# A change to a kernel

A Trainium2 kernel in raw Bass. Each change is traced through the code before it is run; then its result is given, and at the end why.

## The inputs

The reference program's inputs, by name, type and shape:

~~~text
x: float32 [8, 256, 256]
ctx_1024: float32 [8, 256, 256]
mask_Bx1x1xS2_ik0: int32 [8, 1, 1, 256]
L0_attn_w_qkv: float32 [256, 768]
L0_attn_w_out: float32 [256, 256]
L0_attn_bandha_gate: float32 [16, 8]
L0_xattn_Wq: float32 [256, 256]
L0_xattn_bq: float32 [256]
L0_xattn_Wk: float32 [256, 256]
L0_xattn_bk: float32 [256]
L0_xattn_Wv: float32 [256, 256]
L0_xattn_bv: float32 [256]
L0_xattn_Wo: float32 [256, 256]
L0_xattn_bo: float32 [256]
L0_ffn_Wr: float32 [256, 8]
L0_ffn_W1: float32 [8, 256, 1024]
L0_ffn_W2: float32 [8, 1024, 256]
~~~

## The kernel

This version passes the check below. Parts that the changes do not touch are left out, as marked.

~~~python
from contextlib import ExitStack
import concourse.bass as bass
from concourse import mybir
F32 = mybir.dt.float32
BF16 = mybir.dt.bfloat16
F16 = mybir.dt.float16
I32 = mybir.dt.int32
ALU = mybir.AluOpType
ACT = mybir.ActivationFunctionType
X = mybir.AxisListType.X
PMAX = bass.bass_isa.ReduceOp.max
P = 128
B, S, D = 8, 256, 256
H, HD = 16, 16
KT = D // P
TT = S // P
E, F = 8, 1024
FT = F // P
EPS = 1e-5
CAUSAL_FILL = -1e30
MASKED_SCORE = -1e9
TOP = 2
NT = B * TT
TILE = 256
NTILE = (B * S * TOP + E * (TILE - 1)) // TILE
ROOM = B * S + TILE
Q_PARTS = (0, 0, 0, 1, 1, 2)
K_PARTS = (0, 1, 2, 0, 1, 0)
assert len(K_PARTS) == len(Q_PARTS)
STACK = HD * len(Q_PARTS)
PLACES = len(Q_PARTS)
G = P // HD
PRODUCTS = ((0, 1), (1, 0), (0, 0))
X_SCALE = 8.0
W_SCALE = 8.0
LEAST = 2.0 ** -100
EXPONENT = 0x7F800000
TWO_ONES = 1.0 + 0x3F80 / 2 ** 23
MASK_ROWS = 3
MAX_ROWS = 3
# ... lines 41 to 47 stand in the diff
NORM = (9, 10)
VALUES = (9, 9)
C_KEYS = 1
C_KEYS_SPLIT = 5
C_TOKENS_T = 11
C_QUERIES = 12
A_QUERIES = 2
A_KEYS = 4
X2_T = 12
LOGITS = 13
RANKS = 17
def wait(eng, sem, value):
    if value <= 0:
        return
    eng.wait_ge(sem, value)
class Steps:
    def __init__(self, eng, sem, per_batch, batch):
        self.eng, self.sem, self.count, self.end = eng, sem, batch * per_batch, per_batch
        self.n = 0
    def link(self, instruction):
        self.n += 1
        assert self.n <= self.end
        instruction.then_inc(self.sem, 1)
        wait(self.eng, self.sem, self.count + self.n)
    def done(self):
        assert self.n == self.end
class Router:
    def __init__(self, nc, ctx):
        def sb(n, shape, dt):
            return ctx.enter_context(nc.sbuf_tensor(n, shape, dt))
        self.pool_tick = ctx.enter_context(nc.semaphore("pool_tick"))
        self.x2 = sb("x2", [P, NT, D], F32)
        self.pick = sb("pick", [P, TOP, NT, E], F32)
        self.wk = sb("wk", [P, TOP, NT], F32)
        self.place = sb("place", [P, NT, E], F32)
        self.run = sb("run", [P, E], F32)
        self.zeros = sb("zeros", [P, D], F32)
        self.unscale = sb("unscale", [P, E, 2], F32)
        self.parts_d = nc.dram_tensor("expert_parts", (E, 2, P, 2, KT * F), F16, kind="Internal").ap()
        self.below = sb("below", [P, E, E], F32)
        self.rows = sb("rows", [P, B * S // TILE], F32)
        self.tile_no = sb("tile_no", [P, NTILE], F32)
        self.tiles = sb("tiles", [P, E], F32)
        self.first = sb("first", [P, E], F32)
        self.behind = sb("behind", [P, E], F32)
        self.rest = sb("rest", [P, E], I32)
        self.owner = sb("owner", [P, NTILE], I32)
        self.source = sb("source", [P, NTILE], I32)
        self.room_i = sb("room_i", [P, E], I32)
        self.room = sb("room", [P, E], F32)
        self.ys_d = nc.dram_tensor("sorted_y", (NTILE * TILE, D), F32, kind="Internal").ap()
        self.xs_d = nc.dram_tensor("sorted_x", (E * ROOM + TILE, D), F32, kind="Internal").ap()
class Stream:
    def __init__(self, nc, ctx, name, cross):
        def sb(n, shape, dt):
            return ctx.enter_context(nc.sbuf_tensor(f"{name}_{n}", shape, dt))
# ... lines 104 to 178 left out
        if cross:
            self.kv_full = sem("kv_full")
            self.kv_evac = sem("kv_evac")
            self.keep_in = sem("keep_in")
            self.keep_done = sem("keep_done")
            self.bq = sb("bq", [P, KT], F32)
            self.bk = sb("bk", [P, KT], F32)
            self.bv = sb("bv", [P, D], F32)
            self.bo = sb("bo", [P, D], F32)
            self.keep_i = sb("keep_i", [P, S], I32)
            self.keep = self.keep_i[:].bitcast(F32)
        self.mask_rows = MASK_ROWS if cross else 0
        self.max_k = STACK + self.mask_rows
        self.st_k = self.max_k + MAX_ROWS
        self.pp = ctx.enter_context(nc.psum_tensor(f"{name}_pp", [P, 512], F32))
    def order(self, b):
        return min(2 * b + 2, B + b) if self.cross else max(0, 2 * b - 1)
    def head(self, b, h):
        return H * self.order(b) + h
    def through(self, b):
        return 0 if b < 0 else H * (self.order(b) + 1)
def decoder_layer(nc, x, ctx_in, mask, w_q1, w_k1, w_v1, w_o1, gate_raw, wqT, bq, wkT, bk, wvT, bv, woT, bo,
                  w_r, w_1, w_2, out):
    with ExitStack() as outer:
        R = Router(nc, outer)
        with ExitStack() as ctx:
            attention(nc, ctx, R, x, ctx_in, mask, w_q1, w_k1, w_v1, w_o1, gate_raw, wqT, bq, wkT, bk, wvT, bv,
                      woT, bo, w_r, w_1, w_2)
        with ExitStack() as ctx:
            experts(nc, ctx, R, out)
def attention(nc, ctx, R, x, ctx_in, mask, w_q1, w_k1, w_v1, w_o1, gate_raw, wqT, bq, wkT, bk, wvT, bv,
              woT, bo, w_r, w_1, w_2):
    def sb(n, shape, dt):
        return ctx.enter_context(nc.sbuf_tensor(n, shape, dt))
    def sem(n):
        return ctx.enter_context(nc.semaphore(n))
    A = Stream(nc, ctx, "self", False)
    C = Stream(nc, ctx, "cross", True)
    identf = sb("identf", [P, P], F32)
    identb = sb("identb", [P, P], BF16)
    tri_qk = sb("tri_qk", [P, P], BF16)
    tri_kq = sb("tri_kq", [P, P], BF16)
    gate = sb("gate", [P, KT, S], F32)
    more = sb("more", [P, E, B * S // TILE], F32)
    before = sb("before", [P, E, E], F32)
    passed = sb("passed", [P, NTILE, E], F32)
    skipped = sb("skipped", [P, NTILE, E], F32)
    owner_f = sb("owner_f", [P, NTILE], F32)
    start = sb("start", [P, NTILE], F32)
    some = sb("some", [P, NTILE], F32)
    source_f = sb("source_f", [P, NTILE], F32)
    rows_i = sb("rows_i", [P, B * S // TILE], I32)
# ... lines 231 to 238 stand in the diff
    raw = parts[:].rearrange("p s n -> p (s n)").bitcast(F32).rearrange("p (m k n) -> p m k n", m=4, k=KT)
    upper = sb("upper", [P, P], BF16)
    all_ones = sb("all_ones", [P, P], BF16)
    lgm = sb("lgm", [P, TT], F32)
    lgs = sb("lgs", [P, TT, E], F32)
    g = sb("g", [P, TT, E], F32)
    gs = sb("gs", [P, TT], F32)
    gt = sb("gt", [P, TT, E, E], F32)
    eq = sb("eq", [P, TT, E, E], F32)
    rank = sb("rank", [P, TT, E], F32)
    chosen = sb("chosen", [P, TT, E], BF16)
    at = sb("at", [P, TT, E], F32)
    pw = sb("pw", [P, TOP, TT, E], F32)
    slot_f = sb("slot_f", [P, TOP, TT], F32)
    slot = sb("slot", [P, TOP, TT], I32)
    wr = sb("wr", [P, KT, E], F32)
    x2T = sb("x2T", [P, KT, S], F32)
    p = sb("p", [P, 2 * FOUR, 2 * S], F32)
    pm = ctx.enter_context(nc.psum_tensor("pm", [P, 2, 512], F32))
    ps = ctx.enter_context(nc.psum_tensor("ps", [P, 2, 512], F32))
    pv = ctx.enter_context(nc.psum_tensor("pv", [P, 2, 512], F32))
    mrow_i = stage[0:B, 0:S].bitcast(I32)
    mrow = stage[0:B, S:2 * S]
    mres = stage[0:B, 2 * S:3 * S]
    mparts = stage[0:B, 3 * S:3 * S + 3 * S // 2].bitcast(BF16).rearrange("b (s t) -> b s t", s=3)
    mparts_d = nc.dram_tensor("mask_parts", (3, B, S), BF16, kind="Internal").ap()
    ident_ready = sem("ident_ready")
    const_ready = sem("const_ready")
    rows_ready = sem("rows_ready")
    dve_chain = sem("dve_chain")
    pool_setup = sem("pool_setup")
    gate_in = sem("gate_in")
    gate_exp = sem("gate_exp")
    gate_ready = sem("gate_ready")
    placed = sem("placed")
    mask_written = sem("mask_written")
    mask_stacked = sem("mask_stacked")
    x2_written = sem("x2_written")
    x2T_full = sem("x2T_full")
    x2T_evac = sem("x2T_evac")
    max_full = sem("max_full")
    max_read = sem("max_read")
    st_full = sem("st_full")
    exp_done = sem("exp_done")
    pv_full = sem("pv_full")
    pv_evac = sem("pv_evac")
    route_chain = sem("route_chain")
    stage_in = sem("stage_in")
    largest_ready = sem("largest_ready")
    largest_all_ready = sem("largest_all_ready")
    scale_chain = sem("scale_chain")
    scale_ready = sem("scale_ready")
    scaled = sem("scaled")
# ... lines 292 to 308 left out
    def has(i, shift):
        return 0 <= i + shift < B
    @block.sync
    def _(sp):
# ... lines 313 to 363 left out
        def iteration(i, odd):
# ... lines 365 to 383 left out
            if has(i, -2):
                b = i - 2
                wait(sp, C.ln_done, b + 1)
                sp.dma_start(x2[:, bass.ds(b * TT, TT)], C.out[:]).then_inc(x2_written, 16)
# ... lines 388 to 390 left out
        sp.wait_ge(rest_ready, 1)
        for e in range(E):
            row = sp.value_load(R.rest[0:1, e:e + 1], min_val=0, max_val=E * ROOM - TILE)
            sp.dma_start(R.xs_d[bass.ds(row, TILE)].rearrange("(n p) d -> p n d", p=P),
                         R.zeros[:].unsqueeze(1).to_broadcast((P, TILE // P, D))).then_inc(mask_written, 16)
        sp.wait_ge(x2_written, 16 * B)
        sp.wait_ge(mask_written, 16 * (3 + E))
        sp.wait_ge(parts_written, 16 * 2 * E)
    @block.gpsimd
    def _(pool):
        setup = Steps(pool, pool_setup, 100, 0)
        setup.link(pool.memset(identf[:], 0.0))
        setup.link(pool.affine_select(out=identf[:], in_=identf[:], compare_op=ALU.not_equal, fill=1.0, base=0,
                                      pattern=[[-1, P]], channel_multiplier=1))
        pool.drain().then_inc(ident_ready, 1)
        for m in (identb, tri_qk, tri_kq):
            setup.link(pool.memset(m[:], 0.0))
        setup.link(pool.affine_select(out=identb[:], in_=identb[:], compare_op=ALU.not_equal, fill=1.0, base=0,
                                      pattern=[[-1, P]], channel_multiplier=1))
        setup.link(pool.affine_select(out=tri_qk[:], in_=tri_qk[:], compare_op=ALU.is_ge, fill=CAUSAL_FILL,
                                      base=0, pattern=[[-1, P]], channel_multiplier=1))
        setup.link(pool.affine_select(out=tri_kq[:], in_=tri_kq[:], compare_op=ALU.is_ge, fill=CAUSAL_FILL,
                                      base=0, pattern=[[1, P]], channel_multiplier=-1))
        setup.link(pool.memset(zeros[:], 0.0))
        setup.link(pool.memset(R.run[:], 0.0))
        setup.link(pool.memset(below[:], 1.0))
        setup.link(pool.affine_select(out=below[:], in_=below[:], compare_op=ALU.is_gt, fill=0.0, base=0,
                                      pattern=[[1, E], [-1, E]], channel_multiplier=0))
        setup.link(pool.memset(all_ones[:], 1.0))
        setup.link(pool.affine_select(out=upper[:], in_=all_ones[:], compare_op=ALU.is_gt, fill=0.0, base=0,
                                      pattern=[[1, P]], channel_multiplier=-1))
        setup.link(pool.iota(rows_i[:], pattern=[[TILE, B * S // TILE]], base=0, channel_multiplier=0))
        setup.link(pool.tensor_copy(R.rows[:], rows_i[:]))
        setup.link(pool.iota(tile_no_i[:], pattern=[[1, NTILE]], base=0, channel_multiplier=0))
        setup.link(pool.tensor_copy(R.tile_no[:], tile_no_i[:]))
        setup.link(pool.iota(R.room_i[:], pattern=[[ROOM, E]], base=0, channel_multiplier=0))
        setup.link(pool.tensor_copy(R.room[:], R.room_i[:]))
        pool.drain().then_inc(const_ready, 1)
        setup.link(pool.memset(C.v[:], 1.0))
        setup.link(pool.memset(C.qs[STACK:P].bitcast(F32), TWO_ONES))
        setup.link(pool.memset(C.ks[STACK:P].bitcast(F32), TWO_ONES))
        pool.drain().then_inc(const_ready, 1)
        def split_q(T, b):
            wait(pool, T.q_evac, b + 1)
            wait(pool, T.q_stacked, 16 * PLACES * b)
            c = Steps(pool, T.qsplit_chain, 3, b)
            c.link(pool.tensor_copy(T.qp[:, 0], T.qf[:]))
            c.link(pool.tensor_tensor(T.qf[:], T.qf[:], T.qp[:, 0], ALU.subtract))
            c.link(pool.tensor_copy(T.qp[:, 1], T.qf[:]))
            c.done()
# ... lines 441 to 469 stand in the diff
                for k in range(TOP):
                    for t in range(TT):
                        pool.indirect_dma_start(R.xs_d, bass.IndirectOffsetOnAxis(ap=slot[:, k, t:t + 1], axis=0),
                                                C.out[:, t], None).then_inc(scattered, 16)
        schedule(iteration)
        pool.wait_ge(scattered, 16 * TOP * TT * B)
    @block.tensor
    def _(pe):
        pe.wait_ge(ident_ready, 1)
        def transpose(T, src, dst_full):
            for k in range(KT):
                for t in range(TT):
                    o = (k * TT + t) * P
                    last = pe.transpose(T.pp[:, o:o + P], src[:, t, k * P:(k + 1) * P], identf[:])
            last.then_inc(dst_full, 1)
        def features(T, w, rhs, full):
            for m in range(KT):
                for k in range(KT):
                    last = pe.matmul(T.pp[:, m * S:(m + 1) * S], w[:, k, m * P:(m + 1) * P], rhs[:, k, :],
                                     start=(k == 0), stop=(k == KT - 1))
            last.then_inc(full, 1)
        def values(T, b, before, count):
            wait(pe, before, count)
            for t in range(TT):
                o = T.pp[:, t * D:(t + 1) * D]
                for k in range(KT):
                    last = pe.matmul(o, T.cT[:, k, t * P:(t + 1) * P], T.wv[:, k, :],
                                     start=(k == 0), stop=(k == KT - 1))
            last.then_inc(T.v_full, 1)
        def scores_for_max(T, b, par, h):
            if h == 0:
                if T.cross and b == 0:
                    pe.wait_ge(const_ready, 2)
                wait(pe, T.q_stacked, 16 * PLACES * (b + 1))
                wait(pe, T.k_stacked, 16 * PLACES * (b + 1))
                if T.cross:
                    wait(pe, mask_stacked, 16 * (b + 1))
            wait(pe, max_read, T.head(b, h) - 1)
            q, k = T.qs[0:T.max_k, par, h], T.ks[0:T.max_k, par, h]
            bank = pm[:, h % 2]
            if T.cross:
                for t in range(TT):
                    last = pe.matmul(bank[:, t * S:(t + 1) * S], q[:, t * P:(t + 1) * P], k, start=True, stop=True)
            else:
                for t, o in ((0, 0), (1, P)):
                    n = (t + 1) * P
                    pe.matmul(bank[:, o:o + n], q[:, t * P:(t + 1) * P], k[:, 0:n], start=True, stop=False)
                    last = pe.matmul(bank[:, o + n - P:o + n], identb[:], tri_qk[:], start=False, stop=True)
            last.then_inc(max_full, 1)
        def transpose_max(T, b):
# ... lines 520 to 630 left out
        def iteration(i, odd):
            for s in range(H + LAG):
                if has(i, 0) and s < H:
                    scores_for_max(A, i, odd, s)
                if has(i, -2) and s >= LAG:
                    scores(C, i - 2, odd, s - LAG)
                    if s >= LAG + WLAG and (s - LAG - WLAG) % FOUR == FOUR - 1:
                        weigh_four(C, i - 2, (s - LAG - WLAG) // FOUR)
# ... lines 639 to 661 left out
            for s in range(H + LAG):
                if has(i, -1) and s < H:
                    scores_for_max(C, i - 1, 1 - odd, s)
                if has(i, 0) and s >= LAG:
                    scores(A, i, odd, s - LAG)
                    if s >= LAG + WLAG and (s - LAG - WLAG) % FOUR == FOUR - 1:
                        weigh_four(A, i, (s - LAG - WLAG) // FOUR)
# ... lines 669 to 695 left out
                if has(i, -2) and s == H + LAG - 1:
# ... lines 697 to 699 left out
    def _(act):
        nc.scalar.preload_act_table_set("natural_log_exp_and_others")
        act.wait_ge(gate_in, 32)
        act.activation(gate[:], gate[:], ACT.Exp, scale=-1.0).then_inc(gate_exp, 1)
        def place(w, n, factor=1.0):
            act.activation(w[:].rearrange("p k (m n) -> p k m n", m=KT),
                           raw[:, n].rearrange("p k (n m) -> p k m n", m=KT), ACT.Copy, scale=factor).then_inc(placed, 1)
# ... lines 707 to 733 left out
            for t in range(TT):
                last = act.copy(T.v[:, t, :, 0:HD],
                                T.pp[:, t * D:(t + 1) * D].rearrange("p (h d) -> p h d", h=H))
            last.then_inc(T.v_evac, 1)
        def exponentials(T, b, h):
            wait(act, st_full, T.head(b, h) + 1)
            wait(act, pv_full, T.head(b, h) - 2 * FOUR + 1)
            n = 2 * S if T.cross else 2 * S - P
            act.activation(p[:, h % (2 * FOUR), 0:n], ps[:, h % 2, 0:n], ACT.Exp).then_inc(exp_done, 1)
        def evac_weighted(T, b, half):
            wait(act, pv_full, T.head(b, 8 * (half + 1)))
            wait(act, T.weights_full, 2 * b - 1 + half)
            act.copy(T.pvs[:, 2 * half:2 * half + 2], pv[:, half].rearrange("p (g t) -> p g t", g=2))\
               .then_inc(pv_evac, 1)
        def evac_max(T, b):
            wait(act, T.nm_full, b + 1)
            wait(act, T.m_stacked, 16 * b)
            act.copy(T.npT[:], T.pp[:].bitcast(BF16)[0:3 * H, 0:S]).then_inc(T.nm_evac, 1)
        def root(T, b):
            wait(act, T.stats_done, b + 1)
            wait(act, T.rstd_done, b)
            act.activation(T.lnv[:], T.ve[:], ACT.Ln).then_inc(T.ln_taken, 1)
            wait(act, T.ln_taken, b + 1)
            act.activation(T.y0[:], T.lnv[:], ACT.Exp, scale=-0.5).then_inc(T.root_done, 1)
        copy(A.xT[:], pp3(A), A.src_full, 0, A.src_evac)
        act.wait_ge(A.wk_in, 16)
        place(A.wk, 1)
        evac_k(A, 0)
        act.wait_ge(C.wts_in, 16 * 11)
        place(C.wq, 2, D ** -0.5)
        place(C.wk, 3)
        act.activation(C.bq[:], C.bq[:], ACT.Copy, scale=D ** -0.5).then_inc(placed, 1)
        act.wait_ge(placed, 5)
        act.wait_ge(const_ready, 2)
        act.wait_ge(mask_written, 16)
        def end(T, b, s):
            if s == 2:
                evac_weighted(T, b, 1)
            if s == OUT_T[T.cross] + 1:
                copy(T.aT[:], pp3(T), T.aT_full, b, T.aT_evac)
            if s == NORM[T.cross]:
                root(T, b)
        def load_matrix(e, m):
            n = 2 * e + m
            wait(act, low_ready, n)
            src = (w_1, w_2)[m][bass.ds(e, 1)]
            dst = stage[:].rearrange("p (k n) -> p k n", k=(KT, FT)[m])
            act.dma_start(dst, src.rearrange("o (k p) n -> p (o k) n", p=P)).then_inc(stage_in, 16)
        def store_matrix(e, m):
            wait(act, low_ready, 2 * e + m + 1)
            act.dma_start(R.parts_d[bass.ds(e, 1), m].rearrange("o p s n -> p (o s n)"),
# ... lines 785 to 794 stand in the diff
                act.copy(parts[:, 0], stage[:]).then_inc(high_ready, 1)
        def iteration(i, odd):
            for s in range(H + LAG):
                if has(i, -1):
                    b = i - 1
                    if s == 0:
                        copy(C.cT[:], pp3(C), C.kv_full, b, C.kv_evac)
                    high_part(b, 1, s)
                    end(A, b, s)
                    if s == MOVE:
                        store_matrix(b, 1)
                    if s == C_KEYS + 1:
                        evac_k(C, b)
                    if s == C_TOKENS_T + 1:
                        copy(C.xT[:], pp3(C), C.src_full, b, C.src_evac)
                        high_q(C, b)
                if has(i, 0) and s == VALUES[0] + 1:
                    evac_v(A, i)
                if has(i, 0) and s == MOVE:
                    load_matrix(i, 0)
                if has(i, -2) and s == LAG + WLAG + 8:
                    evac_weighted(C, i - 2, 0)
                if has(i, 0) and s == H + 1:
                    evac_max(A, i)
                if has(i, -2) and s >= LAG:
                    exponentials(C, i - 2, s - LAG)
            for s in range(H + LAG):
                if has(i, 1):
                    if s == 1:
                        copy(A.xT[:], pp3(A), A.src_full, i + 1, A.src_evac)
                    if s == A_KEYS + 1:
                        evac_k(A, i + 1)
                if has(i, 0):
                    high_part(i, 0, s)
                    if s == MOVE:
                        store_matrix(i, 0)
                        load_matrix(i, 1)
                if has(i, -2):
                    b = i - 2
                    end(C, b, s)
                    if s == X2_T + 1:
                        wait(act, x2T_full, b + 1)
                        wait(act, logits_full, b)
                        act.copy(x2T[:], pp3(C)).then_inc(x2T_evac, 1)
                    if s == LOGITS + 2:
                        wait(act, logits_read, b + 1)
                        act.activation(g[:], lgs[:], ACT.Exp).then_inc(gate_weights, 1)
                if has(i, 0) and s == LAG + WLAG + 8:
                    evac_weighted(A, i, 0)
                if has(i, -1) and s == H + 1:
                    evac_max(C, i - 1)
                if has(i, 0) and s >= LAG:
                    exponentials(A, i, s - LAG)
        schedule(iteration)
    @block.vector
    def _(dve):
        setup = Steps(dve, dve_chain, 100, 0)
# ... lines 852 to 856 left out
        setup.link(dve.reciprocal(gate[:], gate[:]))
        dve.tensor_scalar(gate[:], gate[:], HD ** -0.5, None, ALU.mult).then_inc(gate_ready, 1)
        dve.wait_ge(gate_ready, 1)
        dve.wait_ge(gate_in, 32)
        setup.link(dve.tensor_scalar(mrow[:], mrow_i[:], 0.0, MASKED_SCORE, ALU.is_equal, ALU.mult))
# ... lines 862 to 866 left out
        def evac_q(T, b):
# ... lines 868 to 874 left out
            else:
                last = dve.tensor_tensor(T.qf[:], T.pp[:].rearrange("p (k t) -> p k t", k=KT), gate[:], ALU.mult)
            last.then_inc(T.q_evac, 1)
        def split_k(T, b):
# ... lines 879 to 884 left out
            c = Steps(dve, T.ksplit_chain, 4 if T.cross else 1, b)
            if T.cross:
                wait(dve, T.keep_done, b + 1)
                c.link(dve.tensor_tensor(T.kf[:], T.kf[:], T.keep.unsqueeze(1).to_broadcast((P, KT, S)),
                                         ALU.mult))
# ... lines 890 to 896 left out
            c.done()
            dve.tensor_tensor(T.kp[:, 2], T.kf[:], T.kp[:, 1], ALU.subtract).then_inc(T.k_split, 1)
        def read_max(T, b, h):
            wait(dve, max_full, T.head(b, h) + 1)
            bank = pm[:, h % 2]
            if T.cross:
                last = dve.tensor_reduce(T.mx[:, :, h], bank.rearrange("p (t k) -> p t k", t=TT), X, ALU.max)
            else:
                last = dve.tensor_reduce(T.mx[:, :, h], bank[:, 0:3 * P].rearrange("p (t k) -> p t k", t=3), X, ALU.max)
            last.then_inc(max_read, 1)
        def split_max(T, b):
            wait(dve, max_read, T.through(b))
            wait(dve, T.nm_full, b)
            c = Steps(dve, T.nm_chain, 4 if T.cross else 5, b)
            if not T.cross:
                c.link(dve.tensor_tensor(T.mx[:, 1], T.mx[:, 1], T.mx[:, 2], ALU.max))
            c.link(dve.tensor_scalar(T.nf[:], T.mx[:, 0:TT], -1.0, None, ALU.mult))
# ... lines 914 to 916 left out
            c.done()
            dve.tensor_tensor(T.np[:, :, 2], T.nr[:], T.np[:, :, 1], ALU.subtract).then_inc(T.nm_split, 1)
        def normalise(T, b, half):
# ... lines 920 to 922 left out
            c = Steps(dve, T.norm_chain, 1, 2 * b + half)
            c.link(dve.reciprocal(T.rec[:], heads[:, :, :, HD]))
            c.done()
            dve.tensor_tensor(T.an[:, :, half * P:(half + 1) * P].rearrange("p t (h c) -> p t h c", c=HD),
                              heads[:, :, :, 0:HD], T.rec[:].unsqueeze(3).to_broadcast((P, TT, H // 2, HD)),
                              ALU.mult).then_inc(T.norm_done, 1)
        def split_q(T, b):
            wait(dve, T.q_evac, b + 1)
            dve.tensor_copy(T.qp[:, 1], T.qf[:]).then_inc(T.qsplit_chain, 1)
            wait(dve, T.qsplit_chain, b + 1)
            dve.tensor_tensor(T.qp[:, 2], T.qf[:], T.qp[:, 1], ALU.subtract).then_inc(T.q_split, 1)
        def split_first(T):
            c = Steps(dve, T.qsplit_chain, 3, 0)
# ... lines 936 to 947 left out
        def residual(T, b):
# ... lines 949 to 954 left out
            c = Steps(dve, T.ln_chain, 6, b)
# ... lines 956 to 960 left out
        def layernorm(T, b, readers):
            wait(dve, T.stats_done, b + 1)
            wait(dve, T.root_done, b + 1)
            c = Steps(dve, T.ln_chain, 6, b)
            c.n = 4
            c.link(dve.tensor_tensor(T.yy[:], T.y0[:], T.y0[:], ALU.mult))
            c.link(dve.scalar_tensor_tensor(T.yy[:], T.yy[:], -0.5, T.ve[:], ALU.mult, ALU.mult))
            c.done()
            dve.scalar_tensor_tensor(T.rstd[:], T.yy[:], 1.5, T.y0[:], ALU.add, ALU.mult).then_inc(T.rstd_done, 1)
# ... lines 970 to 972 left out
            for t in range(TT):
                last = dve.tensor_scalar(T.out[:, t], T.r[:, t], T.mv[:, t, 0:1], T.rstd[:, t:t + 1],
                                         ALU.subtract, ALU.mult)
            last.then_inc(T.ln_done, 1)
        evac_q(A, 0)
        split_first(A)
        split_k(A, 0)
        dve.wait_ge(placed, 5)
        dve.wait_ge(const_ready, 1)
        def route(b, step):
            first = {0: 0, 1: 1, 2: 6, 3: 9, 4: 11}[step]
            c = Steps(dve, route_chain, 15, b)
            c.n = first
            if step == 0:
                wait(dve, logits_full, b + 1)
                l3 = C.pp[:, 0:TT * E].rearrange("p (t e) -> p t e", e=E)
                c.link(dve.tensor_reduce(lgm[:], l3, X, ALU.max))
                dve.tensor_tensor(lgs[:], l3, lgm[:].unsqueeze(2).to_broadcast((P, TT, E)), ALU.subtract)\
                   .then_inc(logits_read, 1)
            if step == 1:
                wait(dve, gate_weights, b + 1)
                c.link(dve.tensor_reduce(gs[:], g[:], X, ALU.add))
                c.link(dve.reciprocal(gs[:], gs[:]))
                c.link(dve.tensor_tensor(g[:], g[:], gs[:].unsqueeze(2).to_broadcast((P, TT, E)), ALU.mult))
                own = g[:].unsqueeze(3).to_broadcast((P, TT, E, E))
                other = g[:].unsqueeze(2).to_broadcast((P, TT, E, E))
                dve.tensor_tensor(gt[:], other, own, ALU.is_gt)
                c.link(dve.tensor_tensor(eq[:], other, own, ALU.is_equal))
                c.link(dve.tensor_tensor(eq[:], eq[:], below[:].unsqueeze(1).to_broadcast((P, TT, E, E)), ALU.mult))
            if step == 2:
                c.link(dve.tensor_tensor(gt[:], gt[:], eq[:], ALU.add))
                c.link(dve.tensor_reduce(rank[:], gt[:], X, ALU.add))
                wait(dve, places_full, b)
                dve.tensor_scalar(chosen[:], rank[:], float(TOP), None, ALU.is_lt).then_inc(chosen_ready, 1)
                for k in range(TOP):
                    last = dve.tensor_scalar(R.pick[:, k, bass.ds(b * TT, TT)], rank[:], float(k), None, ALU.is_equal)
                c.link(last)
            if step == 3:
                wait(dve, places_full, b + 1)
                place = R.place[:, bass.ds(b * TT, TT)]
                c.link(dve.tensor_tensor(place, C.pp[:, 0:TT * E].rearrange("p (t e) -> p t e", e=E),
                                         R.run[:].unsqueeze(1).to_broadcast((P, TT, E)), ALU.add))
                dve.tensor_tensor(R.run[:], R.run[:], C.pp[:, TT * E:(TT + 1) * E], ALU.add).then_inc(places_read, 1)
                c.link(dve.tensor_tensor(at[:], place, R.room[:].unsqueeze(1).to_broadcast((P, TT, E)), ALU.add))
            if step == 4:
                wait(dve, places_read, b + 1)
                for k in range(TOP):
                    last = dve.tensor_tensor(pw[:, k], R.pick[:, k, bass.ds(b * TT, TT)], at[:], ALU.mult)
                c.link(last)
                c.link(dve.tensor_reduce(slot_f[:], pw[:], X, ALU.add))
                wait(dve, scattered, 16 * TOP * TT * b)
                dve.tensor_copy(slot[:], slot_f[:]).then_inc(slot_ready, 1)
                for k in range(TOP):
                    last = dve.tensor_tensor(pw[:, k], R.pick[:, k, bass.ds(b * TT, TT)], g[:], ALU.mult)
                c.link(last)
# ... lines 1028 to 1050 stand in the diff
            if s == WEIGHTED[T.cross] + 1:
                normalise(T, b, 1)
            if s == OUT[T.cross]:
                residual(T, b)
            if s == NORM[T.cross]:
                layernorm(T, b, readers)
        def iteration(i, odd):
            for s in range(H + LAG):
                if has(i, 0) and s < H:
                    read_max(A, i, s)
                if has(i, 0) and s == H - 1:
                    split_max(A, i)
                if has(i, 0):
# ... lines 1064 to 1069 stand in the diff
                        wait(dve, C.k_split, b)
                        dve.tensor_scalar(C.keep, C.keep_i[:], 0.0, None, ALU.not_equal).then_inc(C.keep_done, 1)
                    if s == C_KEYS_SPLIT:
                        split_k(C, b)
                    if s == C_QUERIES:
                        evac_q(C, b)
                        split_q(C, b)
            for s in range(H + LAG):
                if has(i, -1) and s < H:
                    read_max(C, i - 1, s)
                if has(i, -1) and s == H - 1:
                    split_max(C, i - 1)
                if has(i, -2):
                    b = i - 2
                    end(C, b, s, ((x2_written, 16 * b), (x2T_full, b), (scattered, 16 * TOP * TT * b)))
                    if s == LOGITS + 1:
                        route(b, 0)
                    if s in (RANKS, RANKS + 1):
                        route(b, s - RANKS + 1)
                    if s == H + LAG - 1:
                        route(b, 3)
                        route(b, 4)
                if has(i, -1) and s == VALUES[1]:
# ... lines 1093 to 1098 stand in the diff
                    if s == A_KEYS + 1:
                        split_k(A, i + 1)
        schedule(iteration)
        dve.wait_ge(places_read, B)
        def over(table, shape):
            return table.to_broadcast(shape)
        dve.tensor_tensor(R.rest[:], R.run[:], R.room[:], ALU.add).then_inc(rest_ready, 1)
        setup.link(dve.tensor_tensor(more[:], over(R.run[:].unsqueeze(2), (P, E, B * S // TILE)),
                                 over(R.rows[:].unsqueeze(1), (P, E, B * S // TILE)), ALU.is_gt))
        setup.link(dve.tensor_reduce(R.tiles[:], more[:], X, ALU.add))
        setup.link(dve.tensor_tensor(before[:], over(R.tiles[:].unsqueeze(1), (P, E, E)), R.below[:], ALU.mult))
        setup.link(dve.tensor_reduce(R.first[:], before[:], X, ALU.add))
        setup.link(dve.tensor_tensor(R.behind[:], R.first[:], R.tiles[:], ALU.add))
        setup.link(dve.tensor_tensor(passed[:], over(R.behind[:].unsqueeze(1), (P, NTILE, E)),
                                 over(R.tile_no[:].unsqueeze(2), (P, NTILE, E)), ALU.is_le))
        setup.link(dve.tensor_reduce(owner_f[:], passed[:], X, ALU.add))
        setup.link(dve.tensor_tensor(skipped[:], passed[:], over(R.tiles[:].unsqueeze(1), (P, NTILE, E)), ALU.mult))
        setup.link(dve.tensor_reduce(start[:], skipped[:], X, ALU.add))
        setup.link(dve.tensor_tensor(start[:], R.tile_no[:], start[:], ALU.subtract))
        setup.link(dve.tensor_scalar(some[:], owner_f[:], float(E), float(TILE), ALU.is_lt, ALU.mult))
        setup.link(dve.tensor_tensor(start[:], start[:], some[:], ALU.mult))
        setup.link(dve.scalar_tensor_tensor(source_f[:], owner_f[:], float(ROOM), start[:], ALU.mult, ALU.add))
        setup.link(dve.tensor_copy(R.source[:], source_f[:]))
        dve.tensor_scalar(R.owner[:], owner_f[:], float(E - 1), None, ALU.min)
def experts(nc, ctx, R, out):
    def sb(n, shape, dt):
        return ctx.enter_context(nc.sbuf_tensor(n, shape, dt))
    def sem(n):
        return ctx.enter_context(nc.semaphore(n))
    XT = TILE // P
    GROUP = 4
    identf = sb("ident2", [P, P], F32)
    tile_no, first, behind, owner, source, rest = R.tile_no, R.first, R.behind, R.owner, R.source, R.rest
    gs = sb("gs2", [P, NT], F32)
    pw = sb("pw2", [P, TOP, NT, E], F32)
    wk = R.wk
    used = sb("used", [P, NTILE], F32)
    stores_f = sb("stores_f", [P, 2], F32)
    stores = sb("stores", [P, 2], I32)
    nmr = sb("nmr", [P, NT], F32)
    at = sb("at2", [P, NT, E], F32)
    slot_f = sb("slot_f2", [P, TOP, NT], F32)
    slot = sb("slot2", [P, TOP, NT], I32)
    w1 = sb("w1", [P, 2, 2, KT, F], F16)
    w2 = sb("w2", [P, 2, 2, FT, D], F16)
    unscale = sb("unscale2", [P, E], F32)
    factor = sb("factor", [P, TOP, NT], F32)
    xin = sb("xin", [P, 2, XT, D], F32)
    xT = sb("xTt", [P, 2, 2, KT, TILE], F16)
    hid = sb("hid", [P, 2, 2, FT, TILE], F16)
# ... lines 1149 to 1159 left out
    py = ctx.enter_context(nc.psum_tensor("py", [P, 2, 512], F32))
# ... lines 1161 to 1189 left out
    def tile_rows(dram, j):
        return dram[bass.ds(j * TILE, TILE)].rearrange("(t p) d -> p t d", p=P)
    @block.sync
    def _(sp):
        def load_w1(j, u, expert):
            if not (j < 2):
                wait(sp, h_full, 4 * (j - 1))
            sp.dma_start(w1[:, u].rearrange("p s k n -> p (s k n)"),
                         R.parts_d[bass.ds(expert, 1), 0].rearrange("o p s n -> p (o s n)"))\
              .then_inc(w1_in[u], 16)
        def load_w2(j, u, expert):
            if not (j < 2):
                wait(sp, m2_done, j - 1)
            sp.dma_start(w2[:, u].rearrange("p s k n -> p (s k n)"),
                         R.parts_d[bass.ds(expert, 1), 1].rearrange("o p s n -> p (o s n)"))\
              .then_inc(w2_in[u], 16)
        def load_x(j, u):
            if not (j < 2):
                wait(sp, t_done, j - 1)
            row = sp.value_load(source[0:1, bass.ds(j, 1)], min_val=0, max_val=E * ROOM)
            sp.dma_start(xin[:, u], R.xs_d[bass.ds(row, TILE)].rearrange("(t p) d -> p t d", p=P))\
              .then_inc(x_in[u], 16)
        def step(j, u, i):
            expert = sp.value_load(owner[0:1, bass.ds(j, 1)], min_val=0, max_val=E - 1)
# ... lines 1214 to 1235 left out
    def _(pool):
        c = Steps(pool, tables, 100, 0)
        c.link(pool.memset(identf[:], 0.0))
        c.link(pool.affine_select(out=identf[:], in_=identf[:], compare_op=ALU.not_equal, fill=1.0, base=0,
                                  pattern=[[-1, P]], channel_multiplier=1))
# ... lines 1241 to 1247 left out
        for t in range(NT):
            for k in range(TOP):
                pool.indirect_dma_start(yg[:, t, k], None, ys_d,
                                        bass.IndirectOffsetOnAxis(ap=slot[:, k, t:t + 1], axis=0))\
# ... lines 1252 to 1296 left out
    def _(act):
# ... lines 1298 to 1312 left out
        def normalise(s):
            act.wait_ge(rstd_ready, s + 1)
            for t in range(s * GROUP, (s + 1) * GROUP):
                last = act.activation(y[:, t], y[:, t], ACT.Identity, bias=nmr[:, t:t + 1], scale=rstd[:, t:t + 1])
            last.then_inc(outs, 1)
        for s in range(NT // GROUP):
# ... lines 1319 to 1322 left out
            act.activation(y0[:, sl], lnv[:, sl], ACT.Exp, scale=-0.5).then_inc(root, 1)
# ... lines 1324 to 1327 left out
    def _(dve):
        c = Steps(dve, dve_chain, 200, 0)
# ... lines 1330 to 1332 left out
        c.link(dve.scalar_tensor_tensor(at[:], over(first[:].unsqueeze(1), (P, NT, E)), float(TILE), R.place[:],
                                        ALU.mult, ALU.add))
        c.link(dve.tensor_tensor(pw[:], R.pick[:], over(at[:].unsqueeze(1), (P, TOP, NT, E)), ALU.mult))
        c.link(dve.tensor_reduce(slot_f[:], pw[:], X, ALU.add))
        c.link(dve.tensor_tensor(used[:], tile_no[:], over(behind[:, E - 1:E], (P, NTILE)), ALU.is_lt))
        for u in range(2):
            c.link(dve.tensor_reduce(stores_f[:, u:u + 1], used[:, bass.ds(u, (NTILE + 1 - u) // 2, step=2)],
                                     X, ALU.add))
        c.link(dve.tensor_scalar(stores[:], stores_f[:], 16.0, None, ALU.mult))
        dve.tensor_copy(slot[:], slot_f[:]).then_inc(slot_ready, 1)
        c.link(dve.tensor_tensor(gs[:], wk[:, 0], wk[:, 1], ALU.add))
        c.link(dve.reciprocal(gs[:], gs[:]))
        c.link(dve.tensor_tensor(wk[:], wk[:], over(gs[:].unsqueeze(1), (P, TOP, NT)), ALU.mult))
        c.link(dve.scalar_tensor_tensor(unscale[:], R.unscale[:, :, 0], 1.0 / X_SCALE, R.unscale[:, :, 1],
                                        ALU.mult, ALU.mult))
        c.link(dve.tensor_tensor(pw[:], R.pick[:], over(unscale[:].unsqueeze(1).unsqueeze(1), (P, TOP, NT, E)),
                                 ALU.mult))
        c.link(dve.tensor_reduce(factor[:], pw[:], X, ALU.add))
        c.link(dve.tensor_tensor(wk[:], wk[:], factor[:], ALU.mult))
        def evac_x(j, u):
# ... lines 1353 to 1355 left out
            dve.tensor_scalar(xT[:, u, 0], tile, X_SCALE, None, ALU.mult).then_inc(x_high, 1)
            dve.wait_ge(x_high, j + 1)
            dve.scalar_tensor_tensor(xT[:, u, 1], tile, X_SCALE, xT[:, u, 0], ALU.mult, ALU.subtract)\
# ... lines 1359 to 1378 left out
        def finish(s):
# ... lines 1380 to 1382 left out
            c.link(dve.tensor_tensor(yy[:, sl], y0[:, sl], y0[:, sl], ALU.mult))
            c.link(dve.scalar_tensor_tensor(yy[:, sl], yy[:, sl], -0.5, ve[:, sl], ALU.mult, ALU.mult))
            c.link(dve.scalar_tensor_tensor(rstd[:, sl], yy[:, sl], 1.5, y0[:, sl], ALU.add, ALU.mult))
            dve.scalar_tensor_tensor(nmr[:, sl], mv[:, sl, 0], -1.0, rstd[:, sl], ALU.mult, ALU.mult)\
               .then_inc(rstd_ready, 1)
        for s in range(NT // GROUP):
            sl = slice(s * GROUP, (s + 1) * GROUP)
            dve.wait_ge(gathered[s], 16 * TOP * GROUP)
            for k in range(TOP):
                for t in range(s * GROUP, (s + 1) * GROUP):
                    c.n += 1
                    dve.scalar_tensor_tensor(y[:, t], yg[:, t, k], wk[:, k, t:t + 1], (R.x2, y)[k][:, t],
                                             ALU.mult, ALU.add).then_inc(dve_chain, 1)
# ... lines 1396 to 1439 left out
~~~

## The check

Each version is built for the chip and then run in the instruction-level simulator with its race detector on. The run must end, and the outputs must be finite and agree with the reference within bounds. A version can fail by a data race, a semaphore race, a deadlock, NaN or inf, wrong values, a read of memory that it has not written, or a refusal by the build. The simulator fills memory that was never written with NaN and refuses most reads of bytes that still belong to an earlier tile.

## Change 1, to the kernel above

~~~diff
--- before.py
+++ after.py
@@ -41,7 +41,10 @@
 LAG = 5
 WLAG = 2
 FOUR = 4
-MOVE = 7
+MOVE = 12
+MEASURE = 17
+QUARTERS = 4
+SCALE = 4
 WEIGHTED = (3, 2)
 OUT_T = (5, 5)
 OUT = (7, 7)
@@ -231,8 +234,8 @@
     tile_no_i = sb("tile_no_i", [P, NTILE], I32)
     stage = sb("stage", [P, KT * F], F32)
     parts = sb("parts", [P, 2, KT * F], F16)
-    largest = sb("largest", [P, 1], F32)
-    largest_all = sb("largest_all", [P, 1], F32)
+    largest = sb("largest", [P, QUARTERS], F32)
+    largest_all = sb("largest_all", [P, QUARTERS], F32)
     power = sb("power", [P, 1], F32)
     scale = sb("scale", [P, 1], F32)
     x2, zeros, below = R.x2, R.zeros, R.below
@@ -441,29 +444,29 @@
             pool.tensor_tensor(T.qp[:, 2], T.qf[:], T.qp[:, 1], ALU.subtract).then_inc(T.q_split, 1)
         pool.wait_ge(C.wts_in, 16 * 11)
         def largest_of_all(e, m):
-            wait(pool, largest_ready, 2 * e + m + 1)
-            wait(pool, scale_chain, 3 * (2 * e + m))
+            wait(pool, largest_ready, QUARTERS * (2 * e + m + 1))
+            wait(pool, scale_chain, 4 * (2 * e + m))
             pool.partition_all_reduce(largest_all[:], largest[:], P, PMAX).then_inc(largest_all_ready, 1)
         def low_part(e, m):
             wait(pool, high_ready, 2 * e + m + 1)
             pool.tensor_tensor(parts[:, 1], stage[:], parts[:, 0], ALU.subtract).then_inc(low_ready, 1)
         def iteration(i, odd):
-            if has(i, -1):
-                low_part(i - 1, 1)
             if has(i, 0):
                 wait(pool, A.src_in, 16 * (i + 1))
                 wait(pool, A.res_done, i)
                 pool.tensor_copy(A.res[:], A.src[:]).then_inc(A.res_copied, 1)
-                largest_of_all(i, 0)
-                low_part(i, 0)
-            if has(i, 1):
-                split_q(A, i + 1)
             if has(i, -1):
+                low_part(i - 1, 1)
                 wait(pool, A.ln_done, i)
                 wait(pool, C.res_done, i - 1)
                 pool.tensor_tensor(C.res[:], A.out[:], C.bo[:].unsqueeze(1).to_broadcast((P, TT, D)), ALU.add)\
                     .then_inc(C.res_copied, 1)
             if has(i, 0):
+                largest_of_all(i, 0)
+            if has(i, 1):
+                split_q(A, i + 1)
+            if has(i, 0):
+                low_part(i, 0)
                 largest_of_all(i, 1)
             if has(i, -2):
                 wait(pool, slot_ready, i - 1)
@@ -785,10 +788,10 @@
                          parts[:].rearrange("p s n -> p (s n)")).then_inc(parts_written, 16)
         def high_part(e, m, s):
             n = 2 * e + m
-            if s == 0:
+            if s == SCALE + 1:
                 wait(act, scale_ready, n + 1)
                 act.activation(stage[:], stage[:], ACT.Identity, scale=scale[:, 0:1]).then_inc(scaled, 1)
-            if s == 1:
+            if s == SCALE + 2:
                 wait(act, scaled, n + 1)
                 wait(act, placed, 4)
                 wait(act, parts_written, 16 * n)
@@ -1028,23 +1031,27 @@
                 c.link(dve.tensor_reduce(R.wk[:, :, bass.ds(b * TT, TT)], pw[:], X, ALU.add))
                 c.done()
         def measure(e, m, s):
+            n, quarter = 2 * e + m, s - MEASURE
+            if 0 <= quarter < QUARTERS:
+                if quarter == 0:
+                    wait(dve, stage_in, 16 * (n + 1))
+                    wait(dve, largest_all_ready, n)
+                width = KT * F // QUARTERS
+                dve.tensor_reduce(largest[:, quarter:quarter + 1], stage[:, quarter * width:(quarter + 1) * width],
+                                  X, ALU.max, apply_absolute_value=True).then_inc(largest_ready, 1)
+        def rescale(e, m):
             n = 2 * e + m
-            if s == H:
-                wait(dve, stage_in, 16 * (n + 1))
-                wait(dve, largest_all_ready, n)
-                dve.tensor_reduce(largest[:], stage[:], X, ALU.max, apply_absolute_value=True)\
-                   .then_inc(largest_ready, 1)
-            if s == H + LAG - 1:
-                wait(dve, largest_all_ready, n + 1)
-                wait(dve, scaled, n)
-                c = Steps(dve, scale_chain, 3, n)
-                c.link(dve.tensor_scalar(power[:], largest_all[:], LEAST, None, ALU.max))
-                c.link(dve.tensor_scalar(power[:].bitcast(I32), power[:].bitcast(I32), EXPONENT, None,
-                                         ALU.bitwise_and))
-                c.link(dve.reciprocal(scale[:], power[:]))
-                c.done()
-                dve.tensor_scalar(R.unscale[:, bass.ds(e, 1), m], power[:], 1.0 / W_SCALE, None, ALU.mult)
-                dve.tensor_scalar(scale[:], scale[:], W_SCALE, None, ALU.mult).then_inc(scale_ready, 1)
+            wait(dve, largest_all_ready, n + 1)
+            wait(dve, scaled, n)
+            c = Steps(dve, scale_chain, 4, n)
+            c.link(dve.tensor_reduce(power[:], largest_all[:], X, ALU.max))
+            c.link(dve.tensor_scalar(power[:], power[:], LEAST, None, ALU.max))
+            c.link(dve.tensor_scalar(power[:].bitcast(I32), power[:].bitcast(I32), EXPONENT, None,
+                                     ALU.bitwise_and))
+            c.link(dve.reciprocal(scale[:], power[:]))
+            c.done()
+            dve.tensor_scalar(R.unscale[:, bass.ds(e, 1), m], power[:], 1.0 / W_SCALE, None, ALU.mult)
+            dve.tensor_scalar(scale[:], scale[:], W_SCALE, None, ALU.mult).then_inc(scale_ready, 1)
         def end(T, b, s, readers):
             if s == WEIGHTED[T.cross]:
                 normalise(T, b, 0)
@@ -1064,6 +1071,8 @@
                     measure(i, 0, s)
                 if has(i, -1):
                     b = i - 1
+                    if s == SCALE:
+                        rescale(b, 1)
                     end(A, b, s, ((C.res_copied, i - 1), (C.src_full, i - 1)))
                     if s == C_KEYS - 1:
                         wait(dve, C.keep_in, 16 * (b + 1))
@@ -1093,6 +1102,8 @@
                     evac_v(i - 1)
                 if has(i, 0):
                     measure(i, 1, s)
+                    if s == SCALE:
+                        rescale(i, 0)
                 if has(i, 1):
                     if s == A_QUERIES:
                         evac_q(A, i + 1)
~~~

### Trace

1. The hunks in order.
   - Constants: MOVE goes from 7 to 12; MEASURE = 17, QUARTERS = 4 and SCALE = 4 are new.
   - `largest` and `largest_all` grow from [P, 1] to [P, 4] F32.
   - Pool `largest_of_all`: the `largest_ready` target becomes 4 per matrix and `scale_chain` becomes 4 per matrix.
   - Pool `iteration`: `low_part(i - 1, 1)` moves behind the A.res copy; the C.res block moves ahead of `largest_of_all(i, 0)`; `split_q` and `low_part(i, 0)` swap.
   - ACT `high_part`: scaling moves from s = 0 to 5, the high copy from s = 1 to 6.
   - DVE `measure`: one reduction becomes four at s = 17..20. `rescale` becomes its own function with one added reduction.
   - DVE `iteration`: `rescale(b, 1)` at s = 4 of the first half, `rescale(i, 0)` at s = 4 of the second half.

2. Constants and tile growth. Each half runs `for s in range(H + LAG)`, so s = 0..20. Quarter = s - 17 gives 0..3, all inside the loop. The two tiles grow by 12 bytes per partition each, so no space sum is needed.

3. Quartered reduction. `width = KT * F // QUARTERS` = 2048 // 4 = 512; the slices are 0:512, 512:1024, 1024:1536 and 1536:2048, covering `stage` exactly. Each writes one column of `largest`, and all four columns are written before `wait(pool, largest_ready, QUARTERS * (2 * e + m + 1))` passes: 4 for n = 0, 8 for n = 1, 12 for n = 2. Quarter 0 waits `largest_all_ready` at n, so the previous all-reduce has finished reading `largest`. The new operands are F32 in SBUF on VectorE and GpSimd, with no PSUM operand on Pool.

4. The rescale chain. `Steps(dve, scale_chain, 4, n)` makes four links: the reduce, the max, the mask and the reciprocal, and `done()` asserts 4. Each link waits for its own increment, which is what the Trainium skill's VectorE page asks, since the pipeline flush does not make a same-engine read-after-write safe. Pool waits 4 * n before it rewrites `largest_all`, whose only reader is the first link of the chain. The counts agree. `scale` is rewritten after `wait(dve, scaled, n)`, so the previous scaling has read it.

5. `stage` and `parts` with the new ACT steps. For n = 0: load at first-half s = 12 of i = 0, measure at s = 17..20, rescale at second-half s = 4, scaling at 5, high copy at 6, then Pool's low part, store at s = 12 after `wait(act, low_ready, 1)`, then `load_matrix(0, 1)` after `low_ready` 1. `stage` is reloaded only after the low part has read it. `high_part` waits `parts_written` 16 * n before it rewrites `parts[:, 0]`, and Pool's write of `parts[:, 1]` follows through `high_ready`. No race appears.

6. Pool order, i = 0. A.res copy with `A.res_done` 0 (no wait); `has(0, -1)` is false; `largest_of_all(0, 0)` needs `largest_ready` 4, from first-half s = 17..20. `split_q(A, 1)` needs `A.q_evac` 2, from `evac_q(A, 1)` at second-half s = A_QUERIES = 2. `low_part(0, 0)` needs `high_ready` 1, from ACT at second-half s = 6. `largest_of_all(0, 1)` needs 8, from the end of the second half. DVE's `rescale(0, 0)` at second-half s = 4 needs `largest_all_ready` 1, which Pool gives before blocking on anything from the second half. This trip closes.

7. Pool order, i = 1. DVE `rescale(0, 1)` at first-half s = 4 needs `largest_all_ready` 2, given at the end of Pool's trip 0. Pool then waits `A.res_done` 1, tied to `residual(A, 0)` at s = OUT[0] = 7. Does moving `low_part(0, 1)` behind this block ACT? ACT needs `low_ready` 2 only at s = MOVE = 12, and its work for steps up to 11 is issued before that, including `aT` at s = 6 and `root` at s = 9. `A.ln_done` 1 comes from DVE s = 9, and `C.res_done` has target 0, so no wait is issued. `largest_of_all(1, 0)` follows normally. This trip closes too.

8. Pool order, i = 2. The moved block now runs
   `wait(pool, A.ln_done, i)` with 2, then `wait(pool, C.res_done, i - 1)` with 1, before `largest_of_all(2, 0)`.
   Where does the first `C.res_done` come from? The printed caller is `if s == OUT[T.cross]: residual(T, b)` inside `end`, and for C `end(C, b, s, ...)` is called only in the second half under `if has(i, -2)`, with b = i - 2. So `residual(C, 0)` is first reached at i = 2, second half, s = OUT[1] = 7. The body of `residual` is left out, but the semaphore guards reuse of `C.res` after that batch's residual has used it.

9. Does DVE reach that s = 7? In the same second half, an earlier step has
   `if s == SCALE: rescale(i, 0)`, with SCALE = 4, and its first line is `wait(dve, largest_all_ready, n + 1)`. For e = 2, m = 0, n = 4 and the target is 5. By the end of trip 1 Pool has given 4 (two per trip). The fifth is `largest_of_all(2, 0)`, which stands behind the `C.res_done` wait in Pool's program. Pool waits for DVE s = 7; DVE waits at s = 4 for Pool.

10. Can another path break the cycle? `largest_all_ready` is incremented in the printed code only by `largest_of_all`. An earlier `C.res_done` would need C's residual for batch 0 to be signalled before its own residual step; `head` and `order` place C batch 0 at order 2, next to A batch 2 at order 3, so its attention belongs to trip 2 as well. Before the change, `largest_of_all(i, 0)`, `low_part(i, 0)` and `split_q` all stood ahead of the `C.res_done` wait, so the all-reduce did not depend on the second half. The GpSimd queue is strict FIFO by the Trainium skill's TensorE page, and the wait stops Pool's stream in any case. Nothing releases either side.

11. Remaining places. The scatter after `wait(pool, slot_ready, i - 1)` stays last in the trip, with `route(b, 4)` at s = 20, and adds no earlier cycle. In trips 0 and 1 the counts and the accesses to `stage`, `parts`, `largest` and `scale` are ordered, so no race or bad value is found before trip 2.

12. Weighing. The cycle at i = 2 does not depend on timing: Pool holds at `C.res_done` >= 1 and DVE holds at `largest_all_ready` >= 5. The other hunks close. The forecast is a deadlock in the third trip, with `residual`'s unseen body as the only reservation.

Verdict before the run: it deadlocks (chance of passing: 4 in 100).

### Result

The version deadlocked.

~~~text
DeadlockException: Deadlock detected!
simulate(): machine quiescent with 44 timeline(s) still parked — deadlock:
  core 0 I-1790: parked on SemWait { wait: SyncWait { sync_type: semaphore, id: 194, ant_name: Some("max_read"), wait_mode: sem_ge_imm, wait_value: Some(70), wait_reg: None }, receive_overhead_ns: 29 }
  core 0 I-181: parked on SemWait { wait: SyncWait { sync_type: semaphore, id: 109, ant_name: Some("self_q_split"), wait_mode: sem_ge_imm, wait_value: Some(4), wait_reg: None }, receive
~~~

## Trying a fix

Steps 8 and 9 found it. `max_read` stops at 69, after C batch 1's head 4 at DVE s = 4, below 70. `self_q_split` 4 is Pool's unreached `split_q(A, 3)`. The message is cut there. The C.res block must return behind `largest_of_all(i, 0)` and `split_q`.

~~~diff
--- before.py
+++ after.py
@@ -458,8 +458,4 @@
             if has(i, -1):
                 low_part(i - 1, 1)
-                wait(pool, A.ln_done, i)
-                wait(pool, C.res_done, i - 1)
-                pool.tensor_tensor(C.res[:], A.out[:], C.bo[:].unsqueeze(1).to_broadcast((P, TT, D)), ALU.add)\
-                    .then_inc(C.res_copied, 1)
             if has(i, 0):
                 largest_of_all(i, 0)
@@ -468,4 +464,10 @@
             if has(i, 0):
                 low_part(i, 0)
+            if has(i, -1):
+                wait(pool, A.ln_done, i)
+                wait(pool, C.res_done, i - 1)
+                pool.tensor_tensor(C.res[:], A.out[:], C.bo[:].unsqueeze(1).to_broadcast((P, TT, D)), ALU.add)\
+                    .then_inc(C.res_copied, 1)
+            if has(i, 0):
                 largest_of_all(i, 1)
             if has(i, -2):
~~~

Pool now gives `largest_all_ready` 5 and `self_q_split` 4 before it waits for `C.res_done` 1, so DVE can pass s = 4 and reach `residual(C, 0)` at s = 7. `low_part(i, 0)` needs only ACT's s = 6. `C.res_copied` from this trip is first needed in the next one. Counts and tile sizes stay as they were. The quartered reduction and the later MOVE have not yet run past trip 2, and left-out waits could still hide a fault; a pass is likely. Chance of passing: 88 in 100.

The patched version passed the check.

The run confirms that moving the C.res block cures the deadlock; the patched version was not run on a chip. It gives up the change's early place for that block and keeps the rest. "must return behind `largest_of_all(i, 0)` and `split_q`" claims too much: with `rescale(i, 0)` kept at s = 4, the printed cycle asks only for the first. No run tested the places behind `split_q` and `low_part(i, 0)` alone.

## Why change 1 failed

The rule comes from the code: a wait must not stand in an engine's stream ahead of a signal that its own awaited event needs. Before the change, Pool ran `largest_of_all(i, 0)` ahead of the C.res block, and DVE rescaled matrix (i, 0) at s = 20 of the first half, before any residual of C in that trip. A chip would hang too, since the cycle is in the semaphores (not run).

The trace in hindsight. Steps 8 and 9 decided it, and they hold.

Step 10 has a false statement: "its attention belongs to trip 2 as well". C batch 0's max scores run in trip 1, second half, through `scores_for_max(C, i - 1, 1 - odd, s)`; `scores(C, i - 2, ...)` runs in trip 2. The conclusion stands, because the residual call is still at trip 2, s = 7.

Step 8 took from a left-out body that `residual` signals `C.res_done`. The results support this: the count of maxima stops exactly where `rescale` at s = 4 holds DVE, and moving that one block clears the hang.

The pass of the patched version agrees with steps 2 to 6 within the simulator. Step 7 traces a Pool order that the patched version no longer has; the failing run bears out its finding that trip 1 closes, since it stopped in trip 2. No second fault showed.

To carry over. When a wait block moves ahead of a signal in one engine's stream, or its consumer moves to another step, run the first trip in which the wait has a positive target and check that its producer's stream does not first wait for that signal, directly or through another engine.
